# A change to a kernel

A Trainium2 kernel in raw Bass. Each change is traced through the code before it is run; then its result is given, and at the end why.

## The inputs

The reference program's inputs, by name, type and shape:

~~~text
x: float32 [128, 64, 288]
cond_1152: float32 [128, 288]
L0_cond_w_mod: float32 [288, 1728]
L0_cond_b_mod: float32 [1728]
L0_cond_w_qkv: float32 [288, 864]
L0_cond_b_qkv: float32 [864]
L0_cond_g_q: float32 [18]
L0_cond_g_k: float32 [18]
L0_cond_w_proj: float32 [288, 288]
L0_cond_b_proj: float32 [288]
L0_cond_w1: float32 [288, 1152]
L0_cond_b1: float32 [1152]
L0_cond_w2: float32 [1152, 288]
L0_cond_b2: float32 [288]
L1_cond_W_qkv: float32 [288, 864]
L1_cond_b_qkv: float32 [864]
L1_cond_W_proj: float32 [288, 288]
L1_cond_b_proj: float32 [288]
L1_cond_W_fc1: float32 [288, 1152]
L1_cond_b_fc1: float32 [1152]
L1_cond_W_fc2: float32 [1152, 288]
L1_cond_b_fc2: float32 [288]
L1_cond_W_ada: float32 [288, 1728]
L1_cond_b_ada: float32 [1728]
~~~

## The kernel

This version passes the check below. Parts that the changes do not touch are left out, as marked.

~~~python
from contextlib import ExitStack
import concourse.bass as bass
from concourse import mybir
ACT = mybir.ActivationFunctionType
ALU = mybir.AluOpType
AX = mybir.AxisListType
F32 = mybir.dt.float32
F32R = mybir.dt.float32r
I32 = mybir.dt.int32
ds = bass.ds
P = 128
B, L, C = 128, 64, 288
NH, HD = 16, 18
FF = 4 * C
T = B * L // P
SEQS = P // L
EPS = 1e-6
REST = C - 2 * P
BIAS = 3 * REST
SLOT = 64
PAIRS = NH // 2
HALF = NH // 2 * HD
QKVH = 3 * HALF
VW = HD + 1
GROUP = 4
# ... lines 26 to 31 stand in the diff
    if not isinstance(value, int) or value > 0:
        eng.wait_ge(sem, value)
def steps(eng, emit, first, last, extra):
    for i in range(first):
        emit(i, i % 2)
    with eng.Fori(first // 2, last // 2) as r:
        for u in range(2):
# ... lines 39 to 47 stand in the diff
    def __init__(self, nc, ctx, prefix):
        self.nc, self.ctx, self.prefix, self.sems = nc, ctx, prefix, []
        ctx.callback(self.clear)
    def sb(self, name, shape, dt=F32):
        return self.ctx.enter_context(self.nc.sbuf_tensor(self.prefix + name, shape, dt))
    def ps(self, name, shape):
        return self.ctx.enter_context(self.nc.psum_tensor(self.prefix + name, shape, F32))
    def sem(self, name):
        made = self.nc.alloc_semaphore(self.prefix + name)
        self.sems.append(made)
        return made
    def clear(self):
        if self.sems:
            self.nc.clear_and_free_semaphores(self.sems)
            self.nc.all_engine_barrier()
def chunk_rows(c):
    return P if c < 2 else REST
def parity_count(t, parity, each):
    return each // 2 * (t - parity) + each
def three(pe, out, banks, n, acts, weights, rest_rows):
    (a_hi, a_lo, a_rest), (w_hi, w_lo, w_rest) = acts, weights
    for bank in range(banks):
        cols, dst = slice(bank * n, (bank + 1) * n), out[:, bank, 0:n]
        pe.matmul(dst, a_rest[0:rest_rows, :], w_rest[0:rest_rows, cols], start=True, stop=False)
        for c in range(2):
            pe.matmul(dst, a_hi[:, c, :], w_hi[:, c, cols], start=False, stop=False)
            pe.matmul(dst, a_hi[:, c, :], w_lo[:, c, cols], start=False, stop=False)
            last = pe.matmul(dst, a_lo[:, c, :], w_hi[:, c, cols], start=False, stop=(c == 1))
    return last
def transposes(pe, out, tile, rest, ident):
    pe.transpose(out[:, 0:P], tile[:, 0:P], ident[:, :])
    pe.transpose(out[:, P:2 * P], tile[:, P:2 * P], ident[:, :])
    return pe.transpose(out[:, 2 * P:3 * P], rest, ident[:, :])
def normalise(eng, xn, x, mv, rs, t):
    mean, rstd = mv[:, ds(t, 1), 0], rs[:, ds(t, 1)]
    eng.tensor_scalar(xn[:, 0:2 * P].unsqueeze(1), x[:, ds(t, 1), 0:2 * P], mean, rstd, ALU.subtract, ALU.mult)
    return eng.tensor_scalar(xn[:, 2 * P:3 * P].rearrange("p (a r) -> p a r", a=4), x[:, ds(t, 1), 2 * P:C].broadcast_to([P, 4, REST]),
                             mean, rstd, ALU.subtract, ALU.mult)
PT_BANK, XT_BANK, QT_BANK, OT_BANK, KT_BANK = (0, 1), 0, (1, 0), 1, (0, 1)
def modulation(nc, w, res, dram):
    with ExitStack() as ctx:
# ... lines 89 to 98 left out
        bn = k.sb("bn", [P, 2, 6])
# ... lines 100 to 102 left out
        cond_in, x_in, ident_in = k.sem("cond_in"), [k.sem(f"x_in{i}") for i in range(8)], k.sem("ident_in")
        w_in = [k.sem(f"w_in{i}") for i in range(2)]
        exp_done, add_done, rec_done, silu_done = k.sem("exp"), k.sem("add"), k.sem("rec"), k.sem("silu")
        tr_done, condT_done = k.sem("tr_done"), k.sem("condT_done")
        feat_done, feat_read = k.sem("feat_done"), k.sem("feat_read")
        gate_done, gate_read, gate_out = k.sem("gate_done"), k.sem("gate_read"), k.sem("gate_out")
        bn_done, var_done, ones_done = k.sem("bn_done"), k.sem("var_done"), k.sem("ones_done")
        oh_in, rs_done, dup_done = k.sem("oh_in"), k.sem("rs_done"), k.sem("dup_done")
        ADAPT = [(SCALE_MSA, 1.0), (SHIFT_MSA, 0.0), (SCALE_MLP, 1.0), (SHIFT_MLP, 0.0)]
        with nc.Block() as block:
# ... lines 113 to 181 left out
            def _(dve):
                dve.memset(condT[REST:REST + 1, 2, :], 1.0).then_inc(ones_done, 1)
                dve.wait_ge(exp_done, 1)
                dve.tensor_scalar(den[:, :], ex[:, :], 1.0, None, ALU.add).then_inc(add_done, 1)
# ... lines 186 to 188 left out
                dve.tensor_tensor(silu[:, :], cond[:, :], rec[:, :], ALU.mult).then_inc(silu_done, 1)
                for l in range(2):
                    for j, (part, plus) in enumerate(ADAPT):
# ... lines 192 to 194 left out
                        dve.tensor_scalar(dst[:, :, :], feat[m % 2][:, :, :], plus, None, ALU.add).then_inc(feat_read, 1)
# ... lines 196 to 198 left out
                for t in range(T):
# ... lines 200 to 202 left out
                    dve.bn_stats(bn[:, t % 2, :], res["x"][:, t, :]).then_inc(bn_done, 1)
                    dve.wait_ge(bn_done, 2 * t + 1)
                    dve.bn_aggr(res["mv"][:, t, :], bn[:, t % 2, :]).then_inc(bn_done, 1)
                dve.wait_ge(bn_done, 2 * T)
                dve.tensor_scalar(res["ve"][:, :], res["mv"][:, :, 1], EPS, None, ALU.add).then_inc(var_done, 1)
            @block.gpsimd
            def _(pool):
# ... lines 210 to 222 left out
                pool.tensor_tensor(res["rs"][:, :], res["ve"][:, :], res["mhalf"][:, :], ALU.pow).then_inc(rs_done, 1)
def attention(nc, w, res, dram, l):
    with ExitStack() as ctx:
# ... lines 226 to 229 left out
        gains = k.sb("gains", [P, HD])
        attention_weights(nc, w, res, dram, l, wqkv_hi, wqkv_lo, wqkv_rest, wo_hi, wo_lo, wo_rest, gains)
        attention_tiles(nc, w, res, dram, l, wqkv_hi, wqkv_lo, wqkv_rest, wo_hi, wo_lo, wo_rest, gains)
def attention_weights(nc, w, res, dram, l, wqkv_hi, wqkv_lo, wqkv_rest, wo_hi, wo_lo, wo_rest, gains):
    with ExitStack() as ctx:
# ... lines 235 to 240 left out
        gq = k.sb("gq", [P, 2, HD])
        rps = k.ps("rps", [P, 2, 512])
        w_in, o_in, g_in = k.sem("w_in"), k.sem("o_in"), k.sem("g_in")
        mean_done, ready = k.sem("mean_done"), k.sem("ready")
        hi_done, lo_done, ohi_done, rows_done, rhi_done, rlo_done, rows_out = (
            k.sem(n) for n in ("hi", "lo", "ohi", "rows", "rhi", "rlo", "rows_out"))
        shift = res[f"adapt{l}{SHIFT_MSA}"]
        BLOCKS = [(P, slice(0, 2)), (REST + 1, slice(2, 3))]
        with nc.Block() as block:
            @block.sync
            def _(sp):
# ... lines 252 to 263 left out
                if l == 0:
                    for s in range(2):
                        sp.dma_start(gq[:, s, :], w[f"gain{s}"].broadcast_to([P, HD])).then_inc(g_in, 16)
# ... lines 267 to 271 left out
            def _(dve):
                dve.wait_ge(w_in, 9 * 2 * 16)
                if l == 0:
                    for i, (rows, c) in enumerate(BLOCKS):
                        nchunk = c.stop - c.start
                        heads = [raw[0:rows, c, n * QKVH:n * QKVH + 2 * HALF].rearrange("p c (h d) -> p c h d", d=HD) for n in range(2)]
                        for n in range(2):
                            mean = means[0:rows, c, 16 * n:16 * n + 16]
                            dve.tensor_reduce(mean, heads[n], AX.X, ALU.add).then_inc(mean_done, 1)
                            dve.wait_ge(mean_done, 3 * (2 * i + n) + 1)
                            dve.tensor_scalar(mean, mean, 1.0 / HD, None, ALU.mult).then_inc(mean_done, 1)
                            dve.wait_ge(mean_done, 3 * (2 * i + n) + 2)
                            for cc in range(nchunk):
                                last = dve.tensor_tensor(heads[n][:, cc], heads[n][:, cc],
                                                         mean[:, cc].unsqueeze(2).broadcast_to([rows, 16, HD]), ALU.subtract)
                            last.then_inc(mean_done, 1)
                    dve.wait_ge(g_in, 32)
                    dve.tensor_scalar(gq[:, 0, :], gq[:, 0, :], float(HD) ** -0.5, None, ALU.mult).then_inc(mean_done, 1)
                    dve.wait_ge(mean_done, 13)
                    dve.tensor_tensor(gains[:, :], gq[:, 0, :], gq[:, 1, :], ALU.mult).then_inc(ready, 1)
                else:
                    for rows, c in BLOCKS:
                        for n in range(2):
                            kcols = raw[0:rows, c, n * QKVH + HALF:n * QKVH + 2 * HALF]
                            last = dve.tensor_scalar(kcols, kcols, float(HD) ** -0.5, None, ALU.mult)
# ... lines 297 to 303 left out
                dve.tensor_tensor(wo_lo[:, :, :], oraw[:, 0:2, :], wo_hi[:, :, :], ALU.subtract).then_inc(lo_done, 1)
                dve.tensor_tensor(wo_rest[2 * REST:3 * REST, :], oraw[0:REST, 2, :], wo_rest[0:REST, :], ALU.subtract).then_inc(lo_done, 1)
                dve.scalar_tensor_tensor(wo_rest[BIAS:BIAS + 2, :], obias_hi[BIAS:BIAS + 2, :], res["hot"][BIAS:BIAS + 2, PICK:PICK + 1],
                                         obias[BIAS:BIAS + 2, :], ALU.mult, ALU.add).then_inc(lo_done, 1)
                dve.wait_ge(rhi_done, 1)
                dve.tensor_tensor(rows_lo[:, :, :], rps[:, :, 0:QKVH], rows_hi[:, :, :], ALU.subtract).then_inc(rlo_done, 1)
            @block.scalar
            def _(act):
                act.wait_ge(o_in, 48)
                act.activation(wo_hi[:, :, :], oraw[:, 0:2, :], ACT.Copy).then_inc(ohi_done, 1)
                act.activation(wo_rest[0:REST, :], oraw[0:REST, 2, :], ACT.Copy).then_inc(ohi_done, 1)
                act.activation(wo_rest[REST:2 * REST, :], oraw[0:REST, 2, :], ACT.Copy).then_inc(ohi_done, 1)
                act.activation(obias_hi[BIAS:BIAS + 2, :], obias[BIAS:BIAS + 2, :], ACT.Copy).then_inc(ohi_done, 1)
                act.wait_ge(ready, 1)
                act.activation(wqkv_hi[:, :, :], raw[:, 0:2, :], ACT.Copy).then_inc(hi_done, 1)
                for u in range(2):
                    act.activation(wqkv_rest[u][0:REST, :], raw[0:REST, 2, :], ACT.Copy)
                    act.activation(wqkv_rest[u][REST:2 * REST, :], raw[0:REST, 2, :], ACT.Copy).then_inc(hi_done, 1)
                act.wait_ge(rows_done, 1)
                act.activation(rows_hi[:, :, :], rps[:, :, 0:QKVH], ACT.Copy).then_inc(rhi_done, 1)
            @block.tensor
            def _(pe):
                pe.wait_ge(ready, 1)
                for n in range(2):
                    for c in range(3):
                        kk = P if c < 2 else REST + 1
                        mm = pe.matmul(rps[:, n, 0:QKVH], shift[0:kk, c, :], raw[0:kk, c, n * QKVH:(n + 1) * QKVH],
                                       start=(c == 0), stop=(c == 2))
                mm.then_inc(rows_done, 1)
def attention_tiles(nc, w, res, dram, l, wqkv_hi, wqkv_lo, wqkv_rest, wo_hi, wo_lo, wo_rest, gains):
    with ExitStack() as ctx:
        k = Kit(nc, ctx, f"at{l}_")
        normed = lambda: l == 0
        xn = k.sb("xn", [P, 3 * P])
        xs = k.sb("xs", [P, 3, P])
# ... lines 339 to 345 stand in the diff
        kT = k.sb("kT", [P, PAIRS, SEQS, L], F32R)
        mx = k.sb("mx", [P, 16])
        sd = k.sb("sd", [P, 16, L])
# ... lines 349 to 355 stand in the diff
        gate = [k.sb(f"gate{u}", [P, C]) for u in range(2)]
        upd = k.sb("upd", [P, C])
# ... lines 358 to 364 stand in the diff
        gate_in = [k.sem(f"gate_in{u}") for u in range(2)]
        FIRST, EXTRA = 4, 3
        scale = res[f"adapt{l}{SCALE_MSA}"]
        def split_view(bank_ap):
            return bank_ap[:, :, 0:2 * HALF].rearrange("p n (s h d) -> p n s h d", s=2, d=HD)
        with nc.Block() as block:
            @block.sync
            def _(sp):
                def emit(i, u):
                    if within(i, T):
                        wait(sp, s["qkv"], i - 1)
                        for n in range(2):
                            r = BIAS + SEQS * n
                            sp.dma_start(wqkv_rest[u][r:r + SEQS, :].bitcast(F32),
                                         dram[f"qkv_rows{l}"][n, ds(SEQS * i, SEQS), :]).then_inc(rows_in[u], 16)
                        wait(sp, s["upd"], i - 1)
                        for b in range(SEQS):
                            sp.dma_start(gate[u][b * L:(b + 1) * L, :],
                                         dram[f"gate{l}0"][ds(SEQS * i + b, 1), :].broadcast_to([L, C])).then_inc(gate_in[u], 16)
                steps(sp, emit, FIRST, T, 0)
            @block.gpsimd
# ... lines 386 to 392 stand in the diff
                        if normed():
                            rsqrt(pool, t)
                            pool.wait_ge(s["qk"], t + 1)
                            for n in range(2):
# ... lines 397 to 403 stand in the diff
                        pool.wait_ge(s["xhi"], 2 * i + 2)
                        pool.tensor_tensor(x_lo[:, :, :], xs[:, 0:2, :], x_hi[:, :, :], ALU.subtract).then_inc(s["xlo"], 1)
                        pool.wait_ge(s["xlo"], 2 * i + 1)
                        pool.tensor_tensor(x_rest[REST:2 * REST, :], xs[REST:2 * REST, 2, :], x_rest[REST:2 * REST, :],
                                           ALU.subtract).then_inc(s["xlo"], 1)
                        pool.wait_ge(s["xlo"], 2 * i + 2)
# ... lines 410 to 416 stand in the diff
                        pool.wait_ge(s["upd"], t + 1)
                        pool.tensor_tensor(res["x"][:, ds(t, 1), :], res["x"][:, ds(t, 1), :], upd[:, :].unsqueeze(1), ALU.add)\
                            .then_inc(s["x"], 1)
                    if within(i - 3, T):
                        t = i - 3
                        pool.wait_ge(s["ve"], t + 1)
# ... lines 423 to 449 stand in the diff
                def emit(i, u):
                    if within(i, T):
                        wait(dve, s["xT"], i)
                        normalise(dve, xn, res["x"], res["mv"], res["rs"], i).then_inc(s["xn"], 1)
                    t = i - 2
                    if within(t, T):
                        for n in range(2):
                            dve.wait_ge(s["score"], 2 * t + n + 1)
                            dve.tensor_reduce(mx[:, 8 * n:8 * n + 8], sp_[:, n, :].rearrange("p (h q) -> p h q", h=8),
                                              AX.X, ALU.max).then_inc(s["mx"], 1)
                            dve.wait_ge(s["mx"], 2 * t + n + 1)
                            wait(dve, s["exp"], 2 * t + n - 1)
                            dve.tensor_tensor(sd[:, 8 * n:8 * n + 8, :], sp_[:, n, :].rearrange("p (h q) -> p h q", h=8),
                                              mx[:, 8 * n:8 * n + 8].unsqueeze(2).broadcast_to([P, 8, L]),
                                              ALU.subtract).then_inc(s["sub"], 1)
                    t = i - 1
                    if within(t, T):
                        if normed():
                            dve.wait_ge(s["sq"], t + 1)
                            wait(dve, s["qk"], t)
                            dve.tensor_reduce(ss[:, :].rearrange("p (n h) -> p n h", n=2),
# ... lines 471 to 478 stand in the diff
                                last = dve.tensor_tensor(
                                    qk[:, n].rearrange("p s h d -> p (s h) d"),
                                    qp[:, n, 0:2 * HALF].rearrange("p (h d) -> p h d", d=HD),
                                    y0[:, 16 * n:16 * n + 16].unsqueeze(2).broadcast_to([P, 16, HD]), ALU.mult)
                            last.then_inc(s["qk"], 1)
                    if within(i, T):
                        dve.wait_ge(s["xT"], i + 1)
                        wait(dve, s["xlo"], 2 * i)
                        b = scale[:, :, ds(SEQS * i, SEQS)].unsqueeze(3).broadcast_to([P, 3, SEQS, L])
                        dve.tensor_tensor(xs[:, :, :].rearrange("p c (b q) -> p c b q", b=SEQS),
                                          tp[:, XT_BANK, 0:3 * P].rearrange("p (c b q) -> p c b q", c=3, b=SEQS), b,
                                          ALU.mult).then_inc(s["xs"], 1)
                    if within(t, T):
                        dve.wait_ge(s["khi"], t + 1)
                        dve.wait_ge(s["vals"], t + 1)
                        src = [qk[:, :, j] if normed() else split_view(qp[:, :, :])[:, :, j] for j in range(2)]
                        if normed():
                            dve.wait_ge(s["kg"], t + 1)
                        dve.tensor_tensor(stack[:, :, 0, :, 2 * HD:3 * HD], src[0], stack[:, :, 0, :, 0:HD], ALU.subtract)
                        dve.tensor_tensor(stack[:, :, 1, :, HD:2 * HD], src[1], stack[:, :, 1, :, 0:HD], ALU.subtract)\
                            .then_inc(s["klo"], 1)
                    t = i - 2
                    if within(t, T):
                        dve.wait_ge(s["pv"], t + 1)
                        dve.reciprocal(rc[:, :, :], op[:, :, 0:16 * VW].rearrange("p n (g v) -> p n g v", v=VW)[:, :, :, HD])\
                            .then_inc(s["rc"], 1)
                        dve.wait_ge(s["rc"], t + 1)
                        wait(dve, s["oT"], t)
                        for j in range(2):
                            for b in range(SEQS):
                                rows, dst = slice(j * L, (j + 1) * L), slice(b * L, (b + 1) * L)
                                src = op[rows, :, 0:16 * VW].rearrange("p n (g a v) -> p n g a v", g=4, v=VW)[:, :, :, 2 * b + j, 0:HD]
                                fac = rc[rows, :, :].rearrange("p n (g a) -> p n g a", g=4)[:, :, :, 2 * b + j]
                                last = dve.tensor_tensor(
                                    o[dst, :, :].rearrange("p (n g j) d -> p n g j d", n=2, j=2)[:, :, :, j, :], src,
                                    fac.unsqueeze(3).broadcast_to([L, 2, 4, HD]), ALU.mult)
                        last.then_inc(s["o"], 1)
                    t = i - 1
                    if within(t, T):
                        for n in range(2):
                            dve.wait_ge(s["qTt"], 2 * t + n + 1)
                            if n == 0:
                                wait(dve, s["score"], 2 * t)
                            dve.tensor_copy(qT[L:P, 4 * n:4 * n + 4, :, 1, :],
                                            tp[L:P, QT_BANK[n], :].rearrange("p (g b q) -> p g b q", g=4, b=SEQS)).then_inc(s["qTd"], 1)
                    t = i - 2
                    if within(t, T):
                        dve.wait_ge(s["ohi"], 2 * t + 2)
                        dve.tensor_tensor(o_lo[:, :, :], tp[:, OT_BANK, 0:2 * P].rearrange("p (c q) -> p c q", c=2), o_hi[:, :, :],
                                          ALU.subtract)
                        dve.tensor_tensor(o_rest[REST:2 * REST, :], tp[REST:2 * REST, OT_BANK, 2 * P:3 * P],
                                          o_rest[REST:2 * REST, :], ALU.subtract).then_inc(s["olo"], 1)
                    t = i - 1
                    if within(t, T):
                        dve.wait_ge(s["kTt"], 2 * t + 2)
                        dve.tensor_copy(kT[:, 4:8, :, :],
                                        tp[:, KT_BANK[1], :].rearrange("p (g b q) -> p g b q", g=4, b=SEQS)).then_inc(s["kTd"], 1)
                    t = i - 2
                    if within(t, T):
                        dve.wait_ge(s["proj"], t + 1)
                        dve.wait_ge(gate_in[u], parity_count(t, u, 32))
                        wait(dve, s["x"], t)
                        dve.tensor_tensor(upd[:, :], op[:, 0, 0:C], gate[u][:, :], ALU.mult).then_inc(s["upd"], 1)
                    t = i - 3
# ... lines 543 to 549 stand in the diff
                        dve.tensor_scalar(res["ve"][:, ds(t, 1)], mv[:, 1:2], EPS, None, ALU.add).then_inc(s["ve"], 1)
                steps(dve, emit, FIRST, T, EXTRA)
            @block.scalar
            def _(act):
                act.activation(x_rest[BIAS:BIAS + 2 * SEQS, :], res["hot"][BIAS:BIAS + 2 * SEQS, 0:P], ACT.Copy)
                act.activation(o_rest[BIAS:BIAS + 2, :], res["hot"][BIAS:BIAS + 2, ONES:], ACT.Copy).then_inc(s["init"], 1)
                act.wait_ge(s["init"], 7)
                def emit(i, u):
                    t = i - 2
                    if within(t, T):
                        for n in range(2):
                            act.wait_ge(s["sub"], 2 * t + n + 1)
                            wait(act, s["prT"], 2 * t + n - 1)
                            act.activation(pr[:, 8 * n:8 * n + 8, :], sd[:, 8 * n:8 * n + 8, :], ACT.Exp).then_inc(s["exp"], 1)
                    t = i - 1
                    if within(t, T):
                        act.wait_ge(s["qkv"], t + 1)
                        if normed():
                            wait(act, s["ss"], t)
                            act.activation(sq[:, :, :], qp[:, :, 0:2 * HALF], ACT.Square).then_inc(s["sq"], 1)
                        else:
                            wait(act, s["kTt"], 2 * t)
                            act.activation(stack[:, :, :, :, 0:HD].rearrange("p n s h d -> p n (s h) d"),
                                           qp[:, :, 0:2 * HALF].rearrange("p n (h d) -> p n h d", d=HD), ACT.Copy).then_inc(s["khi"], 1)
                        wait(act, s["pv"], t - 1)
                        for b in range(SEQS):
                            rows = slice(b * L, (b + 1) * L)
                            last = act.activation(vals[1 - u][rows, b, :, 0:HD].rearrange("p (n h) d -> p n h d", n=2),
                                                  qp[rows, :, 2 * HALF:QKVH].rearrange("p n (h d) -> p n h d", d=HD), ACT.Copy)
                        last.then_inc(s["vals"], 1)
                    t = i - 2
                    if within(t, T):
                        for n in range(2):
                            act.wait_ge(s["prT"], 2 * t + n + 1)
                            wait(act, s["pv"], t)
                            act.activation(prT[:, 4 * n:4 * n + 4, :], tp[:, PT_BANK[n], :].rearrange("p (g q) -> p g q", g=4),
                                           ACT.Copy).then_inc(s["prTe"], 1)
                    if within(i, T):
                        act.wait_ge(s["xs"], i + 1)
                        wait(act, s["qkv"], i)
                        act.activation(x_hi[:, :, :], xs[:, 0:2, :], ACT.Copy).then_inc(s["xhi"], 1)
                        act.activation(x_rest[0:BIAS, :], xs[0:BIAS, 2, :], ACT.Copy).then_inc(s["xhi"], 1)
                    t = i - 1
                    if within(t, T):
                        if normed():
                            act.wait_ge(s["kg"], t + 1)
                            wait(act, s["kTt"], 2 * t)
                            act.activation(stack[:, :, :, :, 0:HD].rearrange("p n s h d -> p n (s h) d"),
                                           qk[:, :, :, :, :].rearrange("p n s h d -> p n (s h) d"), ACT.Copy).then_inc(s["khi"], 1)
# ... lines 599 to 617 left out
            def _(pe):
                ident, ident_r = res["ident"], res["ident_r"]
                def emit(i, u):
                    t = i - 1
                    if within(t, T):
                        pe.wait_ge(s["xhi"], 2 * t + 2)
                        pe.wait_ge(s["xlo"], 2 * t + 2)
                        pe.wait_ge(rows_in[1 - u], parity_count(t, 1 - u, 32))
                        wait(pe, s["klo"], t)
                        wait(pe, s["vals"], t)
                        three(pe, qp, 2, QKVH, (x_hi, x_lo, x_rest), (wqkv_hi, wqkv_lo, wqkv_rest[1 - u]), BIAS + 2 * SEQS)\
                            .then_inc(s["qkv"], 1)
# ... lines 630 to 642 left out
                    if within(i, T):
                        pe.wait_ge(s["xn"], i + 1)
                        wait(pe, s["prTe"], 2 * (i - 2) + 1)
                        transposes(pe, tp[:, XT_BANK], xn, xn[:, 2 * P:3 * P], ident).then_inc(s["xT"], 1)
                    if within(t, T):
                        pe.wait_ge(s["prTe"], 2 * t + 2)
                        wait(pe, s["upd"], t)
                        for p in range(PAIRS):
                            last = pe.matmul(op[:, p // 4, (p % 4) * 4 * VW:(p % 4 + 1) * 4 * VW], prT[:, p, :],
                                             vals[u][:, :, 2 * p:2 * p + 2, :].rearrange("p b j v -> p b (j v)"),
# ... lines 653 to 655 left out
                    if within(t, T):
                        pe.wait_ge(s["klo"], t + 1)
                        pe.wait_ge(s["kdup"], t + 1)
                        wait(pe, s["prTe"], 2 * t)
                        stack_transposes(pe, 0, 0)
                        if within(i, T):
                            pe.wait_ge(s["xs"], i + 1)
# ... lines 663 to 710 left out
def mlp_weights(nc, w, res, dram, l, w1, w2, b2):
# ... lines 712 to 714 left out
    with ExitStack() as ctx:
# ... lines 716 to 721 left out
        w_in, w2_in = k.sem("w_in"), k.sem("w2_in")
        hi_done, hi2_done, rows_done, rhi_done, rlo_done, rows_out = (
            k.sem(n) for n in ("hi", "hi2", "rows", "rhi", "rlo", "rows_out"))
        shift = res[f"adapt{l}{SHIFT_MLP}"]
        with nc.Block() as block:
# ... lines 727 to 751 left out
            @block.vector
            def _(dve):
                dve.wait_ge(hi_done, 3)
                dve.tensor_tensor(w1_lo[:, :, :], raw[:, 0:2, :], w1_hi[:, :, :], ALU.subtract)
                for u in range(2):
                    dve.tensor_tensor(w1_rest[u][2 * REST:3 * REST, :], raw[0:REST, 2, :], w1_rest[u][0:REST, :], ALU.subtract)
                dve.wait_ge(hi2_done, 2)
                dve.tensor_tensor(w2_lo[:, :, :], raw2[:, :, :], w2_hi[:, :, :], ALU.subtract)
                dve.scalar_tensor_tensor(b2[:, :], braw_hi[:, :], res["hot"][0:2, PICK:PICK + 1], braw[:, :], ALU.mult, ALU.add)
                dve.wait_ge(rhi_done, 1)
                dve.tensor_tensor(rows_lo[:, :, :], rps[:, :, 0:BN], rows_hi[:, :, :], ALU.subtract).then_inc(rlo_done, 1)
            @block.tensor
            def _(pe):
                pe.wait_ge(w_in, 64)
                for n in range(BANKS):
                    for c in range(3):
                        kk = P if c < 2 else REST + 1
                        mm = pe.matmul(rps[:, n, 0:BN], shift[0:kk, c, :], raw[0:kk, c, n * BN:(n + 1) * BN],
                                       start=(c == 0), stop=(c == 2))
                mm.then_inc(rows_done, 1)
def mlp_groups(nc, res, dram, out, l, w1, w2, b2):
    w1_hi, w1_lo, w1_rest = w1
    w2_hi, w2_lo = w2
    NG = T // GROUP
    LAG = 2
    with ExitStack() as ctx:
        k = Kit(nc, ctx, f"mg{l}_")
        xn = k.sb("xn", [P, 3 * P])
        xs = k.sb("xs", [P, 3, P])
        x_hi = [k.sb(f"x_hi{u}", [P, 2, GT], F32R) for u in range(2)]
        x_lo = [k.sb(f"x_lo{u}", [P, 2, GT], F32R) for u in range(2)]
        x_rest = [k.sb(f"x_rest{u}", [P, GT], F32R) for u in range(2)]
        hid = k.sb("hid", [P, 3, GT])
        h_hi, h_lo = k.sb("h_hi", [P, 3, GT], F32R), k.sb("h_lo", [P, 3, GT], F32R)
        ones = k.sb("ones", [2, P], F32R)
# ... lines 787 to 792 stand in the diff
        s = {n: k.sem(n) for n in ("started", "init", "xn", "xT", "xs", "xhi", "xlo", "fc1", "gelu", "hhi", "hlo", "fc2", "upd", "x", "bn", "ve", "rs", "out")}
        rows_in = [k.sem(f"rows_in{u}") for u in range(2)]
        gate_in = [k.sem(f"gate_in{u}") for u in range(2)]
        scale = res[f"adapt{l}{SCALE_MLP}"]
        FIRST, EXTRA = 4, 3
        PREP = (1, 3, 5, 7)
        with nc.Block() as block:
            @block.sync
            def _(sp):
                def emit(i, u):
                    if within(i, NG):
                        wait(sp, s["fc1"], MT * (i - 1))
                        for n in range(2):
                            r = BIAS + GS * n
                            sp.dma_start(w1_rest[u][r:r + GS, :].bitcast(F32), dram[f"fc_rows{l}"][n, ds(GS * i, GS), :]).then_inc(rows_in[u], 16)
                        wait(sp, s["upd"], GROUP * (i - 1))
                        for b in range(SEQS):
                            src = dram[f"gate{l}1"][ds(GS * i, GS), :].rearrange("(j b) c -> b j c", b=SEQS)[b:b + 1]
                            sp.dma_start(gate[u][b * L:(b + 1) * L, :, :], src.broadcast_to([L, GROUP, C])).then_inc(gate_in[u], 16)
                    if l == 1 and within(i - 2, NG):
                        sp.wait_ge(s["x"], GROUP * (i - 1))
                        sp.dma_start(out[ds(GROUP * (i - 2), GROUP)].rearrange("t p c -> p t c"),
                                     res["x"][:, ds(GROUP * (i - 2), GROUP), :]).then_inc(s["out"], 16)
                steps(sp, emit, FIRST, NG, EXTRA)
                if l == 1:
                    sp.wait_ge(s["out"], 16 * NG)
            @block.gpsimd
            def _(pool):
                def prepare(i, u, j):
                    n = GROUP * i + j
                    pool.wait_ge(s["xhi"], 2 * n + 2)
                    cols = slice(j * P, (j + 1) * P)
                    pool.tensor_tensor(x_lo[u][:, :, cols], xs[:, 0:2, :], x_hi[u][:, :, cols], ALU.subtract).then_inc(s["xlo"], 1)
                    pool.wait_ge(s["xlo"], 2 * n + 1)
                    pool.tensor_tensor(x_rest[u][REST:2 * REST, cols], xs[REST:2 * REST, 2, :], x_rest[u][REST:2 * REST, cols],
                                       ALU.subtract).then_inc(s["xlo"], 1)
                    pool.wait_ge(s["xlo"], 2 * n + 2)
                def emit(i, u):
                    g = i - 2
                    if within(g, NG):
                        for j in range(GROUP):
                            n = GROUP * g + j
                            pool.wait_ge(s["upd"], n + 1)
                            pool.tensor_tensor(res["x"][:, ds(n, 1), :], res["x"][:, ds(n, 1), :], upd[:, j % 2:j % 2 + 1, :],
                                               ALU.add).then_inc(s["x"], 1)
                    for j in range(GROUP):
                        if within(i, NG):
                            prepare(i, u, j)
                        if l == 0 and within(g, NG):
                            n = GROUP * g + j
                            pool.wait_ge(s["ve"], n + 1)
                            pool.tensor_tensor(res["rs"][:, ds(n, 1)], res["ve"][:, ds(n, 1)], res["mhalf"][:, 0:1], ALU.pow)\
                                .then_inc(s["rs"], 1)
# ... lines 846 to 852 stand in the diff
                    dve.wait_ge(s["xT"], n + 1)
                    wait(dve, s["xlo"], 2 * n)
                    b = scale[:, :, ds(SEQS * n, SEQS)].unsqueeze(3).broadcast_to([P, 3, SEQS, L])
                    dve.tensor_tensor(xs[:, :, :].rearrange("p c (b q) -> p c b q", b=SEQS),
                                      tp[:, 0:3 * P].rearrange("p (c b q) -> p c b q", c=3, b=SEQS), b, ALU.mult).then_inc(s["xs"], 1)
                def emit(i, u):
                    g = i - 2
                    if within(g, NG):
                        dve.wait_ge(gate_in[u], parity_count(g, u, 32))
                        dve.wait_ge(s["fc2"], MT * (g + 1))
                        for j in range(GROUP):
                            n = GROUP * g + j
                            wait(dve, s["x"], n - 1)
                            dve.tensor_tensor(upd[:, j % 2, :], yp[:, j, 0:C], gate[u][:, j, :], ALU.mult).then_inc(s["upd"], 1)
                    g = i - 1
                    for m in range(MT):
                        if within(g, NG):
                            dve.wait_ge(s["gelu"], MT * g + m + 1)
                            wait(dve, s["fc2"], MT * g + m - 2)
                            dve.tensor_copy(h_hi[:, m % 3, :], hid[:, m % 3, :]).then_inc(s["hhi"], 1)
                            dve.wait_ge(s["hhi"], MT * g + m + 1)
                            dve.tensor_tensor(h_lo[:, m % 3, :], hid[:, m % 3, :], h_hi[:, m % 3, :], ALU.subtract).then_inc(s["hlo"], 1)
                        if within(i, NG) and m in PREP:
                            prepare(i, u, PREP.index(m))
                        if l == 0 and within(i - 2, NG) and m in PREP:
# ... lines 878 to 884 stand in the diff
                            dve.tensor_scalar(res["ve"][:, ds(n, 1)], mv[:, 1:2], EPS, None, ALU.add).then_inc(s["ve"], 1)
                steps(dve, emit, FIRST, NG, EXTRA)
            @block.scalar
            def _(act):
                for u in range(2):
                    act.activation(x_rest[u][BIAS:BIAS + 2 * GS, :], res["hot"][BIAS:BIAS + 2 * GS, P:P + GT], ACT.Copy)
                act.activation(ones[:, :], res["hot"][0:2, ONES:], ACT.Copy).then_inc(s["init"], 1)
                def prepare(i, u, j):
                    n = GROUP * i + j
                    cols = slice(j * P, (j + 1) * P)
                    act.wait_ge(s["xs"], n + 1)
                    if j == 0:
                        wait(act, s["fc1"], MT * (i - 1))
                    act.activation(x_hi[u][:, :, cols], xs[:, 0:2, :], ACT.Copy).then_inc(s["xhi"], 1)
                    act.activation(x_rest[u][0:BIAS, cols], xs[0:BIAS, 2, :], ACT.Copy).then_inc(s["xhi"], 1)
                def emit(i, u):
                    g = i - 1
                    for m in range(MT):
                        if within(g, NG):
                            act.wait_ge(s["fc1"], MT * g + m + 1)
                            wait(act, s["hlo"], MT * g + m - 2)
                            act.activation(hid[:, m % 3, :], hp[m % 3][:, :], ACT.Gelu_apprx_tanh).then_inc(s["gelu"], 1)
                        if within(i, NG) and m in PREP:
                            prepare(i, u, PREP.index(m))
                steps(act, emit, FIRST, NG, EXTRA)
            @block.tensor
            def _(pe):
                pe.wait_ge(s["init"], 1)
                def fc1(g, u, m):
                    wait(pe, s["gelu"], MT * g + m - 2)
                    cols = slice(m * P, (m + 1) * P)
                    dst, rest = hp[m % 3][:, :], BIAS + 2 * GS
                    pe.matmul(dst, w1_rest[u][0:rest, cols], x_rest[u][0:rest, :], start=True, stop=False)
                    for c in range(2):
# ... lines 919 to 934 left out
                def emit(i, u):
                    g = i - 1
                    if within(g, NG):
                        pe.wait_ge(s["xhi"], 2 * GROUP * (g + 1))
                        pe.wait_ge(s["xlo"], 2 * GROUP * (g + 1))
                        pe.wait_ge(rows_in[1 - u], parity_count(g, 1 - u, 32))
                    for m in range(MT + LAG):
# ... lines 942 to 946 left out
                        if within(i, NG) and m in PREP:
                            n = GROUP * i + PREP.index(m)
                            pe.wait_ge(s["xn"], n + 1)
                            wait(pe, s["xs"], n)
                            transposes(pe, tp, xn, xn[:, 2 * P:3 * P], res["ident"]).then_inc(s["xT"], 1)
                steps(pe, emit, FIRST, NG, EXTRA)
def program(nc, w, out):
    with ExitStack() as ctx:
        k = Kit(nc, ctx, "")
        res = {
# ... lines 957 to 959 left out
            "mv": k.sb("mv", [P, T, 2]), "ve": k.sb("ve", [P, T]), "rs": k.sb("rs", [P, T]), "mhalf": k.sb("mhalf", [P, T]),
# ... lines 961 to 982 left out
    return hot, np.eye(P, dtype=np.float32)
NAMES = {"x": "x", "cond_1152": "cond_1152", "gain0": "L0_cond_g_q", "gain1": "L0_cond_g_k"}
for _l, _names in enumerate((
        dict(mod="w_mod b_mod", qkv="w_qkv b_qkv", o="w_proj b_proj", fc1="w1 b1", fc2="w2 b2"),
        dict(mod="W_ada b_ada", qkv="W_qkv b_qkv", o="W_proj b_proj", fc1="W_fc1 b_fc1", fc2="W_fc2 b_fc2"))):
# ... lines 988 to 1009 left out
~~~

## The check

Each version is built for the chip and then run in the instruction-level simulator with its race detector on. The run must end, and the outputs must be finite and agree with the reference within bounds. A version can fail by a data race, a semaphore race, a deadlock, NaN or inf, wrong values, a read of memory that it has not written, or a refusal by the build. The simulator fills memory that was never written with NaN and refuses most reads of bytes that still belong to an earlier tile. The race detector takes semaphore waits and drains, with what follows from them, as order. Queue order serves between TensorE's matmuls and transposes, except in the row-tile case below; on another engine it does not order a compute instruction's write after an earlier compute instruction's read, whatever the distance. It also counts as data races, when nothing orders them, two engines on one PSUM bank and 32-partition quadrant, reads included; two matmuls from different row tiles of one tiling mode into one bank and quadrant; and two Pool instructions in which different Q7 cores both read or both write the same 16 partitions, the cores being counted from each operand's start partition. A wait on an engine's compute instruction covers its earlier compute instructions. Most reads of SBUF or PSUM bytes last written under another tensor's name are refused, padding included.

## Change 1, to the kernel above

~~~diff
--- before.py
+++ after.py
@@ -26,6 +26,7 @@
 GT = GROUP * P
 GS = GROUP * SEQS
 MT = FF // P
+GUESS = float(0x5F3759DF - (1 << 22) - (1 << 30))
 PICK, ONES = P + GT, P + GT + 1
 SHIFT_MSA, SCALE_MSA, GATE_MSA, SHIFT_MLP, SCALE_MLP, GATE_MLP = range(6)
 def wait(eng, sem, value):
@@ -39,9 +40,9 @@
             emit(2 * r + u, u)
     for i in range(last, last + extra):
         emit(i, i % 2)
-def wait_apart(eng, started, sem, value):
+def wait_apart(eng, idle, sem, value):
     eng.wait_ge(sem, value)
-    eng.wait_ge(started, 1)
+    eng.tensor_tensor(idle[:, :], idle[:, :], idle[:, :], ALU.mult)
 def within(t, n):
     return not isinstance(t, int) or 0 <= t < n
 class Kit:
@@ -339,7 +340,7 @@
         x_hi, x_lo, x_rest = k.sb("x_hi", [P, 2, P], F32R), k.sb("x_lo", [P, 2, P], F32R), k.sb("x_rest", [P, P], F32R)
         qk = k.sb("qk", [P, 2, 2, 8, HD])
         sq = k.sb("sq", [P, 2, 16 * HD])
-        ss, ve, y0, y1, t0, t1 = (k.sb(n, [P, 32]) for n in ("ss", "ve", "y0", "y1", "t0", "t1"))
+        ss, vh, y0, t0, t1, three_halves = (k.sb(n, [P, 32]) for n in ("ss", "vh", "y0", "t0", "t1", "three_halves"))
         stack = k.sb("stack", [P, 2, 2, 8, SLOT], F32R)
         vals = [k.sb(f"vals{u}", [P, SEQS, NH, VW]) for u in range(2)]
         qT = k.sb("qT", [P, PAIRS, SEQS, 2, L], F32R)
@@ -349,7 +350,7 @@
         pr = k.sb("pr", [P, 16, L])
         prT = k.sb("prT", [P, PAIRS, P])
         rc = k.sb("rc", [P, 2, 16])
-        idle = k.sb("idle", [P, 1])
+        idle_pool, idle_dve = k.sb("idle_pool", [P, 1]), k.sb("idle_dve", [P, 1])
         o = k.sb("o", [P, NH, HD])
         o_dup = k.sb("o_dup", [P, P])
         o_hi, o_lo, o_rest = k.sb("o_hi", [P, 2, P], F32R), k.sb("o_lo", [P, 2, P], F32R), k.sb("o_rest", [P, P], F32R)
@@ -358,7 +359,7 @@
         bn, mv = k.sb("bn", [P, 6]), k.sb("mv", [P, 2])
         tp, qp, sp_, op = (k.ps(n, [P, 2, 512]) for n in ("tp", "qp", "sp", "op"))
         s = {n: k.sem(n) for n in (
-            "started", "zero", "init", "xn", "xT", "xs", "xhi", "xlo", "qkv", "sq", "ss", "rr", "qk", "kg", "khi", "vals", "klo", "kdup",
+            "started", "zero", "init", "xn", "xT", "xs", "xhi", "xlo", "qkv", "sq", "ss", "vh", "rr", "qk", "kg", "khi", "vals", "klo", "kdup",
             "qTt", "kTt", "qTa", "qTd", "kTa", "kTd", "score", "mx", "sub", "exp", "prT", "prTe", "pv", "rc", "o", "odup",
             "oT", "ohi", "olo", "proj", "upd", "x", "bn", "ve", "rs", "nw")}
         rows_in = [k.sem(f"rows_in{u}") for u in range(2)]
@@ -386,7 +387,9 @@
             def _(pool):
                 pool.memset(stack[:, :, :, :, 3 * HD:SLOT].bitcast(F32), 0.0).then_inc(s["init"], 1)
                 pool.memset(qT[:, :, :, :, :].bitcast(F32), 0.0).then_inc(s["init"], 1)
-                pool.memset(idle[:, :], 0.0).then_inc(s["started"], 1)
+                pool.memset(idle_pool[:, :], 0.0).then_inc(s["started"], 1)
+                pool.memset(three_halves[:, :], 1.5).then_inc(s["started"], 1)
+                pool.wait_ge(s["started"], 2)
                 def emit(i, u):
                     if within(i - 1, T):
                         t = i - 1
@@ -397,7 +400,7 @@
                                 last = pool.tensor_tensor(qk[:, n, 1], qk[:, n, 1],
                                                           gains[:, :].unsqueeze(1).broadcast_to([P, 8, HD]), ALU.mult)
                             last.then_inc(s["kg"], 1)
-                        wait_apart(pool, s["started"], s["khi"], t + 1)
+                        wait_apart(pool, idle_pool, s["khi"], t + 1)
                         pool.tensor_copy(stack[:, :, 0, :, HD:2 * HD], stack[:, :, 0, :, 0:HD])
                         pool.tensor_copy(stack[:, :, 1, :, 2 * HD:3 * HD], stack[:, :, 1, :, 0:HD]).then_inc(s["kdup"], 1)
                     if within(i, T):
@@ -410,7 +413,7 @@
                     if within(i - 2, T):
                         t = i - 2
                         wait(pool, s["oT"], t)
-                        wait_apart(pool, s["started"], s["o"], t + 1)
+                        wait_apart(pool, idle_pool, s["o"], t + 1)
                         pool.tensor_copy(o_dup[:, :].rearrange("p (a r) -> p a r", a=4),
                                          o[:, :, :].rearrange("p h d -> p (h d)")[:, 2 * P:C].unsqueeze(1).broadcast_to([P, 4, REST]))\
                             .then_inc(s["odup"], 1)
@@ -423,27 +426,24 @@
                         pool.tensor_tensor(res["rs"][:, ds(t, 1)], res["ve"][:, ds(t, 1)], res["mhalf"][:, 0:1], ALU.pow)\
                             .then_inc(s["rs"], 1)
                 def rsqrt(pool, t):
-                    STEPS = 13
-                    wait(pool, s["qk"], t)
-                    wait_apart(pool, s["started"], s["ss"], t + 1)
-                    pool.tensor_scalar(y0[:, :].bitcast(I32), ve[:, :].bitcast(I32), -0.5, 1597463007.0, ALU.mult, ALU.add)\
-                        .then_inc(s["nw"], 1)
-                    n = 1
+                    STEPS = 12
+                    pool.wait_ge(s["ss"], t + 1)
+                    n = 0
                     for _ in range(3):
-                        for op_ in (lambda: pool.tensor_tensor(t0[:, :], y0[:, :], y0[:, :], ALU.mult),
-                                    lambda: pool.tensor_tensor(t1[:, :], t0[:, :], ve[:, :], ALU.mult),
-                                    lambda: pool.tensor_scalar(t0[:, :], t1[:, :], -0.5, 1.5, ALU.mult, ALU.add),
-                                    lambda: pool.tensor_tensor(y0[:, :], y0[:, :], t0[:, :], ALU.mult)):
-                            wait_apart(pool, s["started"], s["nw"], STEPS * t + n)
-                            op_().then_inc(s["nw"], 1)
+                        for out_, in0, in1, op_ in ((t0, y0, y0, ALU.mult), (t1, t0, vh, ALU.mult),
+                                                    (t0, t1, three_halves, ALU.add), (y0, y0, t0, ALU.mult)):
+                            if n:
+                                pool.wait_ge(s["nw"], STEPS * t + n)
+                            pool.tensor_tensor(out_[:, :], in0[:, :], in1[:, :], op_).then_inc(s["nw"], 1)
                             n += 1
                 steps(pool, emit, FIRST, T, EXTRA)
                 pool.wait_ge(s["rs"], T)
             @block.vector
             def _(dve):
+                dve.memset(idle_dve[:, :], 0.0).then_inc(s["zero"], 1)
                 for v in vals:
                     dve.memset(v[:, :, :, :], 0.0).then_inc(s["zero"], 1)
-                dve.wait_ge(s["zero"], 2)
+                dve.wait_ge(s["zero"], 3)
                 for v in vals:
                     for b in range(SEQS):
                         dve.memset(v[b * L:(b + 1) * L, b, :, HD:VW], 1.0).then_inc(s["init"], 1)
@@ -471,8 +471,10 @@
                                               sq[:, :, :].rearrange("p n (h d) -> p n h d", d=HD), AX.X, ALU.add)\
                                 .then_inc(s["rr"], 1)
                             dve.wait_ge(s["rr"], t + 1)
-                            dve.tensor_scalar(ve[:, :], ss[:, :], 1.0 / HD, EPS, ALU.mult, ALU.add).then_inc(s["ss"], 1)
-                            dve.wait_ge(s["nw"], 13 * t + 13)
+                            dve.tensor_scalar(vh[:, :], ss[:, :], -0.5 / HD, -0.5 * EPS, ALU.mult, ALU.add).then_inc(s["vh"], 1)
+                            dve.wait_ge(s["vh"], t + 1)
+                            dve.tensor_scalar(y0[:, :].bitcast(I32), vh[:, :].bitcast(I32), -0.5, GUESS, ALU.mult, ALU.add).then_inc(s["ss"], 1)
+                            dve.wait_ge(s["nw"], 12 * t + 12)
                             dve.wait_ge(s["vals"], t + 1)
                             wait(dve, s["klo"], t)
                             for n in range(2):
@@ -543,7 +545,7 @@
                     if within(t, T):
                         dve.wait_ge(s["x"], t + 1)
                         dve.bn_stats(bn[:, :], res["x"][:, ds(t, 1), :]).then_inc(s["bn"], 1)
-                        wait_apart(dve, s["started"], s["bn"], 2 * t + 1)
+                        wait_apart(dve, idle_dve, s["bn"], 2 * t + 1)
                         dve.bn_aggr(mv[:, :], bn[:, :]).then_inc(s["bn"], 1)
                         dve.wait_ge(s["bn"], 2 * t + 2)
                         dve.tensor_copy(res["mv"][:, ds(t, 1), 0], mv[:, 0:1])
@@ -787,6 +789,7 @@
         gate = [k.sb(f"gate{u}", [P, GROUP, C]) for u in range(2)]
         upd = k.sb("upd", [P, 2, C])
         bn, mv = k.sb("bn", [P, 6]), k.sb("mv", [P, 2])
+        idle_dve = k.sb("idle_dve", [P, 1])
         tp = k.ps("tp", [P, 512])
         hp = [k.ps(f"hp{i}", [P, GT]) for i in range(3)]
         yp = k.ps("yp", [P, GROUP, 512])
@@ -846,7 +849,8 @@
                 steps(pool, emit, FIRST, NG, EXTRA)
             @block.vector
             def _(dve):
-                dve.memset(mv[:, :], 0.0).then_inc(s["started"], 1)
+                dve.memset(idle_dve[:, :], 0.0).then_inc(s["started"], 1)
+                dve.wait_ge(s["started"], 1)
                 def prepare(i, u, j):
                     n = GROUP * i + j
                     normalise(dve, xn, res["x"], res["mv"], res["rs"], n).then_inc(s["xn"], 1)
@@ -878,7 +882,7 @@
                             n = GROUP * (i - 2) + PREP.index(m)
                             dve.wait_ge(s["x"], n + 1)
                             dve.bn_stats(bn[:, :], res["x"][:, ds(n, 1), :]).then_inc(s["bn"], 1)
-                            wait_apart(dve, s["started"], s["bn"], 2 * n + 1)
+                            wait_apart(dve, idle_dve, s["bn"], 2 * n + 1)
                             dve.bn_aggr(mv[:, :], bn[:, :]).then_inc(s["bn"], 1)
                             dve.wait_ge(s["bn"], 2 * n + 2)
                             dve.tensor_copy(res["mv"][:, ds(n, 1), 0], mv[:, 0:1])
~~~

### Trace

1. The diff, hunk by hunk.
   - `GUESS` is a new immediate, 1597463007 - 2^22 - 2^30 = 519526879.
   - `wait_apart` loses its second wait and issues `eng.tensor_tensor(idle[:, :], idle[:, :], idle[:, :], ALU.mult)` after the first.
   - In the attention tiles, `ve, y1` give way to `vh, three_halves`. `idle` splits into `idle_pool, idle_dve`. Semaphore `vh` is added.
   - The Pool prologue sets `idle_pool` and `three_halves` and waits `started` >= 2.
   - The Pool calls before the `stack` copies and before `o_dup` now pass `idle_pool`.
   - `rsqrt` goes from 13 to 12 steps, and its `qk` wait and seed instruction are gone.
   - The DVE prologue adds a memset of `idle_dve` and `zero` goes to 3. DVE computes `vh` and the `y0` seed.
   - The `bn` waits use `idle_dve`. The MLP adds its own `idle_dve` and drops the `mv` memset.

2. Is the seed arithmetic right? `vh` is -0.5 * (ss/18 + EPS), always negative and nonzero. Its int32 reading is -2^31 + bits(v) - 2^23. Times -0.5, this is 2^30 - bits(v)/2 + 2^22, and adding `GUESS` leaves 0x5F3759DF - bits(v)/2. For v = 1, bits(vh) is -2147483648 + 1056964608, half of which negated is 545259520; plus 519526879 this is 1064786399, a float near 0.97. The Vector engine computes integers in fp32, so the seed is off by some tens of units in the last places, which Newton steps absorb. The values are right.

3. Are the Newton steps right? t0 = y0*y0, t1 = t0*vh = -0.5 v y², t0 = t1 + 1.5, y0 = y0*t0. Three rounds of four give 12 increments. At t = 0 the second instruction waits `nw` >= 1 and the last makes 12, which matches `dve.wait_ge(s["nw"], 12 * t + 12)`. At t = 63 the last value is 768, which DVE waits for. Each step after the first waits for its predecessor, so reads and overwrites inside the chain are ordered.

4. Does the removed `wait(pool, s["qk"], t)` leave `y0` open? DVE runs `wait(dve, s["qk"], t)` before the reduce, then `ss`, `vh` and the seed, which increments `s["ss"]`. Pool's `pool.wait_ge(s["ss"], t + 1)` inherits that order, so last trip's `qk` reads of `y0` are finished. Overwriting `vh` follows DVE's earlier wait for all 12 steps of t - 1. Pool's first `t0` write at t follows its own last `t0` read of t - 1 through `nw`, DVE and `ss`. These accesses are covered.

5. Are the new names written before they are read? `three_halves` and `idle_pool` are set by Pool memsets and followed by `pool.wait_ge(s["started"], 2)`. `idle_dve` is set by DVE, followed by `zero` >= 3 with one plus two increments. The `init` total stays 2 + 4 + 1 = 7. In the MLP, `idle_dve` is waited by `started` >= 1, and the first access to `mv` is `bn_aggr`, a write. All the new tiles are SBUF fp32 on partition 0, which both engines accept. Space changes by a few bytes per partition.

6. `wait_apart` on DVE: each call reads and writes `idle_dve` with no increment of its own. The `bn_aggr` after it increments `bn`, and `dve.wait_ge(s["bn"], 2 * t + 2)` follows before the next call. A wait on a later compute instruction covers the engine's earlier compute instructions, so call t is ordered before call t + 1. The MLP has the same pair with n.

7. `wait_apart` on Pool has two calls per trip: A before the `stack` copies (t = i - 1), B before `o_dup` (t = i - 2). Both read and write `idle_pool`. What orders A before B in a middle trip, i = 10? Between them stand the `x_lo` and `x_rest` subtractions and `pool.wait_ge(s["xlo"], 2 * i + 1)`, then `2 * i + 2`. Those are Pool instructions after A, so A is complete. B then reaches the next trip's A through `pool.wait_ge(s["upd"], t + 1)`: assuming the projection needs `odup` (PE lines left out), that is ordered; the next trip's B is in any case behind its own `xlo` wait.

8. What about the tail? T = 64, and `steps(pool, emit, FIRST, T, EXTRA)` runs i = 64, 65, 66 as plain ints. At i = 64, `within(64, 64)` is false, so the whole `x_lo` section with its `xlo` waits is skipped. `within(63, 64)` holds, so A runs with t = 63 and waits `khi` >= 64. `within(62, 64)` holds, so B runs with t = 62. Between A and B the only waits are `wait(pool, s["oT"], t)` at 62 and `s["o"]` >= 63.

9. Does `o` >= 63 imply that A of trip 64 completed? A has no increment; its first visible successor is the copy that increments `kdup` to 64. DVE raises `o` to 63 in its own trip 64, after `khi`, `vals`, `kg` (a Pool instruction before A), `pv` >= 63, `rc` and `oT` >= 62. None of these is `kdup`. On PE, the printed `pe.wait_ge(s["kdup"], t + 1)` stands after the matmuls into `op` for t = 62 in that trip, so `pv` = 63 does not follow from it. DVE's `qTt` wait for t = 63 comes after `o`. ACT raises `khi` before A can start. Some PE lines are left out, but the printed order puts the `kdup` wait behind the `pv` matmuls, and no printed line feeds it to `o` at 63.

10. Does queue order close it? B writes `idle_pool`, which A reads, and B reads what A writes. Under the check, queue order outside TensorE does not order a compute instruction's write after an earlier compute instruction's read at any distance. The Trainium skill's GPSIMD page likewise says completion does not hold back the next Pool instruction. So A and B of trip 64 touch the same [128, 1] bytes with nothing between them as order. At i = 65 A is absent, and i = 64's B is behind `upd` at 63, subject to the left-out projection.

11. Weighing: the arithmetic, the counts and the new buffers hold. The fault found is the pair of scratch multiplies on `idle_pool` at trip 64, where the `xlo` wait that separates them in trips 2 to 63 is missing. It lies on the fixed program path, already in layer 0, and does not depend on data. The values stay 0, so nothing numerical would show; the forecast is a data race report. The remaining doubt is a hidden ordering through left-out lines.

Verdict before the run: it fails with a data race (chance of passing: 22 in 100).

### Result

The version failed with a data race.

~~~text
RaceCondition: Single-core race (core 0)
READ(at0_idle_pool) without proper synchronization with prior op WRITE(at0_idle_pool) which is Pool instruction #1488, but this READ is only synchronized with Pool instructions through #1487.
Prior Instruction I-1119 :  PL TensorTensor wait:S[at0_khi]>=64 out=[dt.float32@at0_idle_pool_set:[[1, 128], [1, 1]]] in=[dt.float32@at0_idle_pool_set:[[1, 128], [1, 1]], dt.float32@at0_idle_pool_set:[[1, 128], [1, 1]]] op=AluOpType.mult 
Current Instruction I-1124 :  PL TensorTensor wait:S[at0_o]>=63 out=[dt.float32@at0_idle_pool_set:[[1, 128], [1, 1]]] in=[dt.float32@at0_idle_pool_set:[[1, 128], [1, 1]], dt.float32@at0_idle_pool_set:[[1, 128], [1, 1]]] op=AluOpType.mult 
~~~

## Trying a fix

Steps 7 to 10 found it: I-1119 (`at0_khi` >= 64) is the multiply before the `stack` copies, I-1124 (`at0_o` >= 63) the one before `o_dup`, and order reaches only #1487, not #1488. Each call site needs its own scratch, since no printed wait separates them at i = 64.

~~~diff
--- before.py
+++ after.py
@@ -351,5 +351,5 @@
         prT = k.sb("prT", [P, PAIRS, P])
         rc = k.sb("rc", [P, 2, 16])
-        idle_pool, idle_dve = k.sb("idle_pool", [P, 1]), k.sb("idle_dve", [P, 1])
+        idle_pool, idle_odup, idle_dve = (k.sb(n, [P, 1]) for n in ("idle_pool", "idle_odup", "idle_dve"))
         o = k.sb("o", [P, NH, HD])
         o_dup = k.sb("o_dup", [P, P])
@@ -389,6 +389,7 @@
                 pool.memset(qT[:, :, :, :, :].bitcast(F32), 0.0).then_inc(s["init"], 1)
                 pool.memset(idle_pool[:, :], 0.0).then_inc(s["started"], 1)
+                pool.memset(idle_odup[:, :], 0.0).then_inc(s["started"], 1)
                 pool.memset(three_halves[:, :], 1.5).then_inc(s["started"], 1)
-                pool.wait_ge(s["started"], 2)
+                pool.wait_ge(s["started"], 3)
                 def emit(i, u):
                     if within(i - 1, T):
@@ -414,5 +415,5 @@
                         t = i - 2
                         wait(pool, s["oT"], t)
-                        wait_apart(pool, idle_pool, s["o"], t + 1)
+                        wait_apart(pool, idle_odup, s["o"], t + 1)
                         pool.tensor_copy(o_dup[:, :].rearrange("p (a r) -> p a r", a=4),
                                          o[:, :, :].rearrange("p h d -> p (h d)")[:, 2 * P:C].unsqueeze(1).broadcast_to([P, 4, REST]))\
~~~

`idle_pool` is now touched once a trip, and the `xlo` waits separate those touches. `idle_odup` is touched after `oT` >= t, which likely implies the previous `odup`, since PE must wait for `o_dup` before transposing it. `started` reaches 3 from three memsets. The new tile takes four bytes per partition before any padding. What remains is a left-out PE line that breaks this order, or a later fault in layer 1 or the MLP. Chance of passing: 87 in 100.

The patched version passed the check.

The run confirms that separate tiles end the reported race; the patched version was not run on a chip. The patch removes the shared bytes that the message names: `idle_pool` and `idle_odup` share none. The multiplies still compute only zeros that nothing else reads, so it quiets the check rather than mending a result on a chip. It costs one more [128, 1] tile and one memset, and gives up no part of the change. The try says that each call site "needs its own scratch", which is too strong: in trip 64 a wait for `s["kdup"]` >= 64 between the two calls would also cover the first multiply. The forecast's "PE must wait" is a guess at left-out lines. The `wait_apart` calls on DVE need no mending, as the `bn` waits order them.

## Why change 1 failed

The check's rule decides the case: between these two Pool instructions queue order does not count, so a wait or a drain must cover the earlier write. Before the change `wait_apart` held only two waits and touched no memory. A chip would likely not be harmed: the tile starts at partition 0, each Q7 core reads only partitions it wrote itself, the GPSIMD page's hazard is a read of another core's partitions, and every value stays 0.

The trace in hindsight. The forecast was right. Steps 8 to 10 decided it, and they hold.

The bound in step 11, "separates them in trips 2 to 63", recounts correctly, since `within(i - 2, T)` starts at 2 and `within(i, T)` ends at 63.

Step 7's order from one trip's second call to the next and step 9's order on PE rested partly on left-out lines. The message settles the doubt in step 9. The patched version still has the second call in successive trips on one tile, and it passed.

To carry over. When a dummy instruction on a scratch tile is called from two places on an engine other than TensorE, check in every trip, the tail trips with their dropped sections included, that a wait or a drain, directly or through what follows from it, covers the first call before the second reads or writes the tile.
